# A change to a kernel

A Trainium2 kernel in Tile. Each change is traced through the code before it is run; then its result is given, and at the end why.

## The inputs

The reference program's inputs, by name, type and shape:

~~~text
x: float32 [4, 256, 256]
itok_BxS_13_99985: int32 [4, 256]
ctx_2048: float32 [4, 256, 256]
itok_BxS_0_1023: int32 [4, 256]
mask_BxSx4224_bf0: bool [4, 256, 528]
L0_ffn_gate_w: float32 [256, 768]
L0_ffn_up_w: float32 [256, 768]
L0_ffn_down_w: float32 [768, 256]
L0_ffn_gate_scale: float32 [768]
L0_ffn_up_scale: float32 [768]
L0_ffn_down_scale: float32 [256]
L1_ffn_w1: float32 [704, 256]
L1_ffn_w2: float32 [256, 704]
L1_ffn_w3: float32 [704, 256]
L2_xattn_wq: float32 [256, 256]
L2_xattn_wk: float32 [256, 256]
L2_xattn_wv: float32 [256, 256]
L2_xattn_wo: float32 [256, 256]
L2_ffn_gate_w: float32 [1024, 256]
L2_ffn_gate_b: float32 [1024]
L2_ffn_val_w: float32 [1024, 256]
L2_ffn_val_b: float32 [1024]
L2_ffn_out_w: float32 [256, 1024]
L2_ffn_out_b: float32 [256]
L3_xattn_W_kvc: float32 [256, 64]
L3_xattn_W_dq: float32 [256, 96]
L3_xattn_W_uq: float32 [96, 2048]
L3_xattn_W_qr: float32 [96, 1024]
L3_xattn_W_uk: float32 [64, 2048]
L3_xattn_W_kr: float32 [64, 64]
L3_xattn_W_uv: float32 [64, 2048]
L3_xattn_W_o: float32 [2048, 256]
L3_ffn_gate_w: float32 [256, 64]
L3_ffn_gate_proj_w: float32 [64, 256, 96]
L3_ffn_up_proj_w: float32 [64, 256, 96]
L3_ffn_down_proj_w: float32 [64, 96, 256]
~~~

## The kernel

This version passes the check below.

~~~python
from contextlib import ExitStack
import numpy as np
import concourse.bacc as bacc
import concourse.bass as bass
import concourse.tile as tile
from concourse import mybir
from concourse._compat import with_exitstack
from concourse.bass_utils import run_bass_kernel_spmd
from concourse.masks import make_identity
F32 = mybir.dt.float32
BF16 = mybir.dt.bfloat16
I32 = mybir.dt.int32
AF = mybir.ActivationFunctionType
ALU = mybir.AluOpType
AX = mybir.AxisListType
P = 128
B, S, D = 4, 256, 256
NTOK = B * S
NT = NTOK // P
CH = 512
NCH = NTOK // CH
TPC = CH // P
LN_EPS = 1e-5
QEPS = 1e-5
ROUND = 1.5 * 2.0**23
E0, VOCAB_PER_E0 = 4, 12500 // 4
I0 = 768
H1, DH1 = 8, 32
I1 = 704
I2 = 1024
H3, HD3, R3, QC3, KVC3, LOOKBACK = 16, 128, 64, 96, 64, 8
NEG = 1e30
E3, I3, K3 = 64, 96, 8
GU_GROUP, DN_GROUP = 4, 8
CAP = 192
RPP = 2 * CAP // P
NROWS = E3 * CAP
def chunks_of(n):
    return [(i, min(P, n - i)) for i in range(0, n, P)]
@with_exitstack
def model(ctx: ExitStack, tc: tile.TileContext, a: dict, out: bass.AP):
    nc = tc.nc
    PSUM = bass.MemoryType.PSUM
    const = ctx.enter_context(tc.tile_pool(name="const", bufs=1))
    stage = ctx.enter_context(tc.tile_pool(name="stage", bufs=8))
    psum = ctx.enter_context(tc.tile_pool(name="psum", bufs=2, space=PSUM))
    small = ctx.enter_context(tc.tile_pool(name="small", bufs=6))
    acts = ctx.enter_context(tc.tile_pool(name="acts", bufs=2))
    dram = ctx.enter_context(tc.tile_pool(name="dram", bufs=1, space=bass.MemoryType.DRAM))
    def ps_mm(shape, name):
        return psum.tile(shape, F32, tag="mm", name=name, bufs=4)
    def ps_tp(shape, name, dtype=F32):
        return psum.tile(shape, dtype, tag="tp", name=name, bufs=2)
    def ps_acc(shape, name):
        return psum.tile(shape, F32, tag="acc", name=name, bufs=2)
    def staged(parts, cols, name):
        t = stage.tile([P, 2048], F32, tag="stg", name=name)
        return t[:parts, :cols]
    def act2(shape, name, dtype=F32):
        return acts.tile(shape, dtype, tag="act2", name=name, bufs=12)
    def act4(shape, name):
        return acts.tile(shape, F32, tag="act4", name=name, bufs=8)
    def scal(n, name):
        return small.tile([P, n], F32, tag=f"s{n}", name=name)
    xb = [const.tile([P, 2, D], F32, tag=f"x{b}", name=f"x{b}") for b in range(B)]
    def x_t(t):
        return xb[t // 2][:, t % 2, :]
    for b in range(B):
        nc.sync.dma_start(xb[b], a["x"][b].rearrange("(h p) d -> p h d", p=P))
    ctxT = const.tile([P, 2, NTOK], F32, tag="ctxT", name="ctxT")
    nc.scalar.dma_start(ctxT, a["ctxT"].rearrange("(c p) r -> p c r", p=P))
    ids = const.tile([P, 2 * NT], I32, tag="ids", name="ids")
    nc.sync.dma_start(ids, a["ids"])
    ident = const.tile([P, P], F32, tag="ident", name="ident")
    make_identity(nc, ident)
    identb = const.tile([P, P], BF16, tag="identb", name="identb")
    nc.vector.tensor_copy(identb, ident)
    ones = const.tile([P, P], F32, tag="ones", name="ones")
    nc.gpsimd.memset(ones, 1.0)
    mhalf = const.tile([P, 1], F32, tag="mhalf", name="mhalf")
    nc.gpsimd.memset(mhalf, -0.5)
    w0 = []
    for name in ("w0_gate", "w0_up"):
        t = staged(P, 2 * I0, name)
        nc.sync.dma_start(
            t.rearrange("p (c i) -> p c i", c=2), a[name].rearrange("(c p) i -> p c i", p=P)
        )
        w0.append(t)
    t = staged(P, 6 * D, "w0_down")
    nc.sync.dma_start(
        t.rearrange("p (c d) -> p c d", c=6), a["w0_down"].rearrange("(c p) d -> p c d", p=P)
    )
    w0.append(t)
    sc0 = const.tile([P, 12], F32, tag="sc0", name="sc0")
    nc.sync.dma_start(sc0, a["w0_scales"])
    def row_bcast(name, n):
        t = const.tile([P, n], F32, tag=name, name=name)
        nc.sync.dma_start(t, a[name].partition_broadcast(P))
        return t
    dsc0 = row_bcast("w0_dscale", D)
    cx = const.tile([P, NT, D], F32, tag="cx", name="cx")
    nc.sync.dma_start(cx, a["ctx"].rearrange("b (h p) d -> p (b h) d", p=P))
    def layernorm(t):
        st = small.tile([P, 6], F32, tag="bst", name="bst")
        nc.vector.bn_stats(st, x_t(t))
        mv = scal(2, "mv")
        nc.vector.bn_aggr(mv, st)
        rstd = scal(1, "rstd")
        nc.gpsimd.tensor_scalar(rstd, mv[:, 1:2], LN_EPS, None, ALU.add)
        nc.gpsimd.tensor_tensor(rstd, rstd, mhalf, ALU.pow)
        h = acts.tile([P, D], F32, tag="h", name="h", bufs=4)
        nc.vector.tensor_scalar(h, x_t(t), mv[:, 0:1], rstd, ALU.subtract, ALU.mult)
        return h
    def ln_transposed(c):
        hT = act4([P, 2, CH], "hT")
        for k in range(TPC):
            h = layernorm(c * TPC + k)
            tp = ps_tp([P, 2, P], "tp_h")
            for dc in range(2):
                nc.tensor.transpose(tp[:, dc, :], h[:, dc * P : (dc + 1) * P], ident)
            nc.scalar.copy(hT[:, :, k * P : (k + 1) * P], tp)
        return hT
    def add_to_x(t, y):
        nc.vector.tensor_add(x_t(t), y, x_t(t))
    def softmax_rows(e, s, rows, scale):
        nb = scal(rows, "nb")
        nc.vector.tensor_reduce(nb, s, AX.X, ALU.max, negate=True)
        if scale != 1.0:
            nc.gpsimd.tensor_scalar(nb, nb, scale, None, ALU.mult)
        tot = scal(rows, "tot")
        for r in range(rows):
            nc.scalar.activation(
                e[:, r, :], s[:, r, :], AF.Exp, bias=nb[:, r : r + 1], scale=scale,
                accum_out=tot[:, r : r + 1],
            )
        inv = scal(rows, "inv")
        nc.vector.reciprocal(inv, tot)
        for r in range(rows):
            nc.vector.tensor_scalar_mul(e[:, r, :], e[:, r, :], inv[:, r : r + 1])
    def fp8_round(w):
        m = act4(w.shape, "q8")
        nc.vector.tensor_scalar(
            m.bitcast(I32), w.bitcast(I32), 0x7F800000, None, ALU.bitwise_and
        )
        nc.vector.tensor_scalar(m, m, 2.0**-6, 1.5 * 2.0**20, ALU.max, ALU.mult)
        nc.vector.tensor_add(w, w, m)
        nc.vector.tensor_sub(w, w, m)
        nc.vector.tensor_scalar(m, w, 1.1 * 2.0**119, 0.0, ALU.mult, ALU.mult)
        nc.gpsimd.tensor_add(w, w, m)
    def ternary(parts, n_weights, name):
        ab = scal(len(parts), name + "_ab")
        nc.gpsimd.memset(ab, 0.0)
        for k, (w, _) in enumerate(parts):
            nc.vector.tensor_reduce(
                ab[: w.shape[0], k : k + 1], w, AX.X, ALU.add, apply_absolute_value=True
            )
        ps = ps_acc([P, len(parts)], "ps_ab")
        nc.tensor.matmul(ps, ones, ab, start=True, stop=True)
        mean = const.tile([P, 1], F32, tag=name + "_m", name=name + "_m")
        nc.vector.tensor_reduce(mean, ps, AX.X, ALU.add)
        nc.vector.tensor_scalar(mean, mean, 1.0 / n_weights, QEPS, ALU.mult, ALU.max)
        inv = scal(1, name + "_i")
        nc.vector.reciprocal(inv, mean)
        for w, q in parts:
            r = inv[: w.shape[0]]
            nc.vector.tensor_scalar(w, w, r, 1.0, ALU.mult, ALU.min)
            nc.vector.tensor_scalar(w, w, -1.0, ROUND, ALU.max, ALU.add)
            nc.vector.tensor_scalar(q, w, ROUND, None, ALU.subtract)
        return mean
    def quantise(src, n, c_w):
        am = scal(1, "am")
        nc.vector.tensor_reduce(am, src, AX.X, ALU.max, apply_absolute_value=True)
        nc.vector.tensor_scalar(am, am, QEPS, None, ALU.max)
        s = scal(1, "qs")
        nc.vector.reciprocal(s, am)
        nc.vector.tensor_scalar(s, s, 127.0, None, ALU.mult)
        big = act4([P, n], "qbig")
        nc.vector.tensor_scalar(big, src, s, ROUND, ALU.mult, ALU.add)
        q = act2([P, n], "q", BF16)
        nc.vector.tensor_scalar(q, big, ROUND, None, ALU.subtract)
        back = []
        for c in c_w:
            k = scal(1, "qb")
            nc.vector.tensor_scalar(k, am, c, 1.0 / 127.0, ALU.mult, ALU.mult)
            back.append(k)
        return q, back
    def transposed_bf16(q, n):
        cs = chunks_of(n)
        tp = ps_tp([P, len(cs), P], "tp_q", BF16)
        qT = act2([P, len(cs), P], "qT", BF16)
        for k, (o, w) in enumerate(cs):
            nc.tensor.transpose(tp[:w, k, :], q[:, o : o + w], identb)
        full = n // P
        nc.scalar.copy(qT[:, :full, :], tp[:, :full, :])
        if n % P:
            nc.scalar.copy(qT[: n % P, full, :], tp[: n % P, full, :])
        return qT
    idf = const.tile([P, 2 * NT], F32, tag="idf", name="idf")
    nc.vector.tensor_copy(idf, ids)
    emask = const.tile([P, E0, NT], F32, tag="emask", name="emask")
    for e in range(E0):
        lo, hi = float(e * VOCAB_PER_E0), float((e + 1) * VOCAB_PER_E0)
        m = emask[:, e, :]
        if e == 0:
            nc.vector.tensor_scalar(m, idf[:, :NT], hi, None, ALU.is_lt)
        elif e == E0 - 1:
            nc.vector.tensor_scalar(m, idf[:, :NT], lo, None, ALU.is_ge)
        else:
            below = scal(NT, "below")
            nc.vector.tensor_scalar(below, idf[:, :NT], hi, None, ALU.is_lt)
            nc.vector.scalar_tensor_tensor(m, idf[:, :NT], lo, below, ALU.is_ge, ALU.mult)
    def ctx_rows(dc, b, o, n):
        return ctxT[:, dc, b * S + o : b * S + o + n]
    for c in range(NCH):
        hT = ln_transposed(c)
        for e in range(E0):
            gu = act4([P, 2, CH], "gu0")
            for fc in range(2):
                ps = ps_mm([P, CH], "ps_p")
                for dc in range(2):
                    nc.tensor.matmul(
                        ps, ctx_rows(dc, e, fc * P, P), hT[:, dc, :],
                        start=dc == 0, stop=dc == 1,
                    )
                g = act2([P, CH], "g0")
                nc.scalar.activation(g, ps, AF.Silu)
                nc.vector.tensor_mul(gu[:, fc, :], ps, g)
            for k in range(TPC):
                t = c * TPC + k
                y = ps_acc([P, D], "ps_y")
                for fc in range(2):
                    nc.tensor.matmul(
                        y, gu[:, fc, k * P : (k + 1) * P], ctx_rows(fc, e, 0, D),
                        start=fc == 0, stop=fc == 1,
                    )
                nc.vector.scalar_tensor_tensor(
                    x_t(t), y, emask[:, e, t : t + 1], x_t(t), ALU.mult, ALU.add
                )
    for w in w0:
        for half in range(2):
            n = w.shape[1] // 2
            fp8_round(w[:, half * n : (half + 1) * n])
    wg0 = w0[0].rearrange("p (c i) -> p c i", c=2)
    wu0 = w0[1].rearrange("p (c i) -> p c i", c=2)
    wd0 = w0[2].rearrange("p (c d) -> p c d", c=6)
    st1 = []
    for name in ("w1_1", "w1_3"):
        t = staged(P, 2 * I1, name)
        nc.sync.dma_start(
            t.rearrange("p (c i) -> p c i", c=2), a[name].rearrange("(c p) i -> p c i", p=P)
        )
        st1.append(t)
    t = staged(P, 6 * D, "w1_2")
    nc.sync.dma_start(
        t[:, : 5 * D].rearrange("p (c d) -> p c d", c=5),
        a["w1_2"][: 5 * P].rearrange("(c p) d -> p c d", p=P),
    )
    nc.sync.dma_start(t[: I1 - 5 * P, 5 * D :], a["w1_2"][5 * P :])
    st1.append(t)
    for c in range(NCH):
        hT = ln_transposed(c)
        fuse = [act4([P, 2, CH], "fuse") for _ in range(3)]
        for ic in range(6):
            pg, pu = ps_mm([P, CH], "ps_g"), ps_mm([P, CH], "ps_u")
            for ps, w in ((pg, wg0), (pu, wu0)):
                for dc in range(2):
                    nc.tensor.matmul(
                        ps, w[:, dc, ic * P : (ic + 1) * P], hT[:, dc, :],
                        start=dc == 0, stop=dc == 1,
                    )
            g = act2([P, CH], "g1")
            nc.scalar.activation(g, pg, AF.Silu, scale=sc0[:, ic : ic + 1])
            nc.vector.scalar_tensor_tensor(
                fuse[ic // 2][:, ic % 2, :], pu, sc0[:, 6 + ic : 7 + ic], g, ALU.mult, ALU.mult
            )
        for k in range(TPC):
            y = ps_acc([P, D], "ps_y")
            for ic in range(6):
                nc.tensor.matmul(
                    y, fuse[ic // 2][:, ic % 2, k * P : (k + 1) * P], wd0[:, ic, :],
                    start=ic == 0, stop=ic == 5,
                )
            ys = acts.tile([P, D], F32, tag="ys", name="ys", bufs=2)
            nc.vector.tensor_mul(ys, y, dsc0)
            nc.gpsimd.tensor_add(x_t(c * TPC + k), ys, x_t(c * TPC + k))
    q1 = [const.tile([P, 2 * I1], BF16, tag=f"q1{k}", name=f"q1{k}") for k in range(2)]
    q12 = const.tile([P, 6 * D], BF16, tag="q12", name="q12")
    mean1 = [ternary([(st1[k], q1[k])], I1 * D, f"t1{k}") for k in range(2)]
    lastp = I1 - 5 * P
    mean12 = ternary(
        [(st1[2][:, : 5 * D], q12[:, : 5 * D]), (st1[2][:lastp, 5 * D :], q12[:lastp, 5 * D :])],
        I1 * D, "t12",
    )
    w2x = {}
    w2_all = staged(P, 8 * D, "w2_all").rearrange("p (w c e) -> p w c e", w=4, c=2)
    for k, name in enumerate(("w2_q", "w2_k", "w2_v", "w2_o")):
        w2x[name] = w2_all[:, k]
        nc.sync.dma_start(w2x[name], a[name].rearrange("(c p) e -> p c e", p=P))
    st2 = []
    for name, c in (("w2_gate", 2), ("w2_val", 2), ("w2_out", 8)):
        t = staged(P, 2 * I2, name)
        nc.sync.dma_start(
            t.rearrange("p (c i) -> p c i", c=c), a[name].rearrange("(c p) i -> p c i", p=P)
        )
        st2.append(t)
    b2g, b2v, b2o = row_bcast("b2_gate", I2), row_bcast("b2_val", I2), row_bcast("b2_out", D)
    for t in range(NT):
        b, half = t // 2, t % 2
        h = layernorm(t)
        o = ps_acc([P, S], "ps_o")
        for j in range(P // DH1):
            r = slice(j * DH1, (j + 1) * DH1)
            s = ps_mm([P, 2, S], "ps_s")
            for mt in range(2):
                nc.tensor.matmul(
                    s[:, mt, :], h[r, mt * P : (mt + 1) * P], cx[r, t, :], start=True, stop=True
                )
            e = act2([P, 2, S], "e1")
            softmax_rows(e, s, 2, DH1**-0.5)
            tp = ps_tp([P, 2, S], "tp_e")
            for n in range(2):
                for mt in range(2):
                    nc.tensor.transpose(
                        tp[:, n, mt * P : (mt + 1) * P], e[:, mt, n * P : (n + 1) * P], ident
                    )
            eT = act2([P, 2, S], "eT1")
            nc.scalar.copy(eT, tp)
            for n in range(2):
                nc.tensor.matmul(
                    o[r, :], ctx_rows(n, b, half * P + j * DH1, DH1), eT[:, n, :],
                    start=n == 0, stop=n == 1,
                )
        add_to_x(t, o)
    for t in range(NT):
        h = layernorm(t)
        q, (k1, k3) = quantise(h, D, mean1)
        qT = transposed_bf16(q, D)
        gv = []
        for w, n in ((q1[0], "g"), (q1[1], "u")):
            pair = []
            for nh in range(2):
                ps = ps_mm([P, I1 // 2], "ps_" + n)
                for dc in range(2):
                    o = dc * I1 + nh * (I1 // 2)
                    nc.tensor.matmul(
                        ps, qT[:, dc, :], w[:, o : o + I1 // 2], start=dc == 0, stop=dc == 1
                    )
                pair.append(ps)
            gv.append(pair)
        hh = act4([P, I1], "hh1")
        for nh in range(2):
            cols = slice(nh * (I1 // 2), (nh + 1) * (I1 // 2))
            g = act2([P, I1 // 2], "g2")
            nc.scalar.activation(g, gv[0][nh], AF.Silu, scale=k1)
            nc.vector.scalar_tensor_tensor(hh[:, cols], gv[1][nh], k3, g, ALU.mult, ALU.mult)
        q, (k2,) = quantise(hh, I1, [mean12])
        qT = transposed_bf16(q, I1)
        y = ps_acc([P, D], "ps_y")
        cs = chunks_of(I1)
        for k, (_, w) in enumerate(cs):
            nc.tensor.matmul(
                y, qT[:w, k, :], q12[:w, k * D : (k + 1) * D],
                start=k == 0, stop=k == len(cs) - 1,
            )
        nc.vector.scalar_tensor_tensor(x_t(t), y, k2, x_t(t), ALU.mult, ALU.add)
    q2 = [const.tile([P, 2 * I2], BF16, tag=f"q2{k}", name=f"q2{k}") for k in range(3)]
    mean2 = [ternary([(st2[k], q2[k])], I2 * D, f"t2{k}") for k in range(3)]
    w3 = {}
    for name, cols in (("w3_kvc", KVC3), ("w3_dq", QC3)):
        w3[name] = const.tile([P, 2, cols], F32, tag=name, name=name)
        nc.sync.dma_start(w3[name], a[name].rearrange("(c p) e -> p c e", p=P))
    for name in ("w3_kr", "w3_krot"):
        w3[name] = const.tile([KVC3, R3], F32, tag=name, name=name)
        nc.sync.dma_start(w3[name], a[name])
    rope = const.tile([P, 2, S], F32, tag="rope", name="rope")
    nc.sync.dma_start(rope[KVC3:, :, :], a["rope"])
    wq3 = staged(QC3, H3 * P, "wq3").rearrange("c (h k) -> c h k", h=H3)
    nc.sync.dma_start(wq3[:, :, KVC3:], a["w3_qr"].rearrange("c (h r) -> c h r", h=H3))
    wrot3 = const.tile([QC3, H3, R3], F32, tag="wrot3", name="wrot3")
    nc.sync.dma_start(wrot3, a["w3_qrot"].rearrange("c (h r) -> c h r", h=H3))
    uqT = staged(P, H3 * QC3, "w3_uqT").rearrange("p (h c) -> p h c", h=H3)
    nc.sync.dma_start(uqT, a["w3_uqT"])
    kv_st = staged(P, 2 * H3 * KVC3, "w3_ukvT")
    ukT = kv_st[:, : H3 * KVC3].rearrange("p (h c) -> p h c", h=H3)
    uvT = kv_st[:, H3 * KVC3 :].rearrange("p (h c) -> p h c", h=H3)
    nc.sync.dma_start(ukT, a["w3_ukT"])
    nc.sync.dma_start(uvT, a["w3_uvT"])
    wo3 = []
    for k in range(2):
        t = staged(P, 8 * D, f"w3_o{k}").rearrange("p (h e) -> p h e", h=8)
        nc.sync.dma_start(
            t, a["w3_o"][k * 8 * HD3 : (k + 1) * 8 * HD3].rearrange("(h p) e -> p h e", p=HD3)
        )
        wo3.append(t)
    gate3 = const.tile([P, 2, E3], F32, tag="gate3", name="gate3")
    nc.sync.dma_start(gate3, a["w3_gate"].rearrange("(c p) e -> p c e", p=P))
    for c in range(NCH):
        hT = ln_transposed(c)
        qk = []
        for name in ("w2_q", "w2_k"):
            dst = act4([P, 2, CH], name + "T")
            for ec in range(2):
                ps = ps_mm([P, CH], "ps_qk")
                for dc in range(2):
                    nc.tensor.matmul(
                        ps, w2x[name][:, dc, ec * P : (ec + 1) * P], hT[:, dc, :],
                        start=dc == 0, stop=dc == 1,
                    )
                nc.scalar.copy(dst[:, ec, :], ps)
            qk.append(dst)
        qT, kT = qk
        vn = act4([P, TPC, D], "vn")
        for k in range(TPC):
            ps = ps_acc([P, D], "ps_v")
            for dc in range(2):
                nc.tensor.matmul(
                    ps, hT[:, dc, k * P : (k + 1) * P], w2x["w2_v"][:, dc, :],
                    start=dc == 0, stop=dc == 1,
                )
            nc.vector.tensor_copy(vn[:, k, :], ps)
        for bb in range(CH // S):
            b, o = c * (CH // S) + bb, bb * S
            eT = act4([P, 4, S], "eT2")
            for qt in range(2):
                s = ps_mm([P, 1, 2 * S], "ps_s2")
                for half in range(2):
                    for ec in range(2):
                        keys = kT[:, ec, o : o + S] if half else ctx_rows(ec, b, 0, S)
                        nc.tensor.matmul(
                            s[:, 0, half * S : (half + 1) * S],
                            qT[:, ec, o + qt * P : o + (qt + 1) * P], keys,
                            start=ec == 0, stop=ec == 1,
                        )
                e = act2([P, 1, 2 * S], "e2")
                softmax_rows(e, s, 1, D**-0.5)
                tp = ps_tp([P, 4, P], "tp_e2")
                for kc in range(4):
                    nc.tensor.transpose(tp[:, kc, :], e[:, 0, kc * P : (kc + 1) * P], ident)
                nc.scalar.copy(eT[:, :, qt * P : (qt + 1) * P], tp)
            po = ps_mm([P, 2, S], "ps_oT")
            for ec in range(2):
                for kc in range(4):
                    v = cx[:, 2 * b + kc, :] if kc < 2 else vn[:, 2 * bb + kc - 2, :]
                    nc.tensor.matmul(
                        po[:, ec, :], v[:, ec * P : (ec + 1) * P], eT[:, kc, :],
                        start=kc == 0, stop=kc == 3,
                    )
            oT = act2([P, 2, S], "oT")
            nc.vector.tensor_copy(oT, po)
            for qt in range(2):
                y = ps_acc([P, D], "ps_y")
                for ec in range(2):
                    nc.tensor.matmul(
                        y, oT[:, ec, qt * P : (qt + 1) * P], w2x["w2_o"][:, ec, :],
                        start=ec == 0, stop=ec == 1,
                    )
                add_to_x(2 * b + qt, y)
    for t in range(NT):
        h = layernorm(t)
        q, (kg, kv) = quantise(h, D, mean2[:2])
        qT = transposed_bf16(q, D)
        hh = act4([P, I2], "hh2")
        for nh in range(2):
            cols = slice(nh * CH, (nh + 1) * CH)
            pre = []
            for w, k, bias in ((q2[0], kg, b2g), (q2[1], kv, b2v)):
                ps = ps_mm([P, CH], "ps_gv")
                for dc in range(2):
                    o = dc * I2 + nh * CH
                    nc.tensor.matmul(
                        ps, qT[:, dc, :], w[:, o : o + CH], start=dc == 0, stop=dc == 1
                    )
                g = act2([P, CH], "g3")
                nc.vector.scalar_tensor_tensor(g, ps, k, bias[:, cols], ALU.mult, ALU.add)
                pre.append(g)
            nc.scalar.activation(pre[0], pre[0], AF.Silu)
            nc.gpsimd.tensor_mul(hh[:, cols], pre[0], pre[1])
        q, (ko,) = quantise(hh, I2, mean2[2:])
        qT = transposed_bf16(q, I2)
        y = ps_acc([P, D], "ps_y")
        for k in range(8):
            nc.tensor.matmul(
                y, qT[:, k, :], q2[2][:, k * D : (k + 1) * D], start=k == 0, stop=k == 7
            )
        ys = acts.tile([P, D], F32, tag="ys", name="ys", bufs=2)
        nc.vector.scalar_tensor_tensor(ys, y, ko, b2o, ALU.mult, ALU.add)
        nc.gpsimd.tensor_add(x_t(t), ys, x_t(t))
    for g in range(2):
        ps = ps_mm([QC3, 8, KVC3], "ps_A")
        for k in range(8):
            nc.tensor.matmul(
                ps[:, k, :], uqT[:, g * 8 + k, :], ukT[:, g * 8 + k, :], start=True, stop=True
            )
        nc.vector.tensor_copy(wq3[:, g * 8 : (g + 1) * 8, :KVC3], ps)
    bo3 = staged(P, H3 // 2 * D, "bo3").rearrange("p (h e) -> p h e", h=H3 // 2)
    for hp in range(H3 // 2):
        ps = ps_acc([P, D], "ps_B")
        for k in range(2):
            hd = 2 * hp + k
            nc.tensor.matmul(
                ps[k * KVC3 : (k + 1) * KVC3, :], uvT[:, hd, :], wo3[hd // 8][:, hd % 8, :],
                start=True, stop=True,
            )
        nc.scalar.copy(bo3[:, hp, :], ps)
    kcat = const.tile([P, NTOK], F32, tag="kcat", name="kcat")
    kvc = const.tile([P, NT, KVC3], F32, tag="kvc", name="kvc")
    lat, rot = slice(0, KVC3), slice(KVC3, P)
    def rotated(dst, raw, turned):
        parts = []
        for k, src in enumerate((raw, turned)):
            t = act2([P, CH // S, S], "rt")
            nc.vector.tensor_mul(
                t[rot],
                src[rot, :].rearrange("p (b s) -> p b s", s=S),
                rope[rot, k, :].unsqueeze(1).to_broadcast([R3, CH // S, S]),
            )
            parts.append(t)
        nc.gpsimd.tensor_add(dst.rearrange("p (b s) -> p b s", s=S), parts[0][rot], parts[1][rot])
    for c in range(NCH):
        cols = slice(c * CH, (c + 1) * CH)
        ps = ps_mm([P, CH], "ps_kv")
        for dc in range(2):
            nc.tensor.matmul(
                ps[lat, :], w3["w3_kvc"][:, dc, :], ctxT[:, dc, cols], start=dc == 0, stop=dc == 1
            )
        nc.scalar.copy(kcat[lat, cols], ps[lat, :])
        raw, turned = ps_mm([P, CH], "ps_kr"), ps_mm([P, CH], "ps_kt")
        nc.tensor.matmul(raw[rot, :], w3["w3_kr"], kcat[lat, cols], start=True, stop=True)
        nc.tensor.matmul(turned[rot, :], w3["w3_krot"], kcat[lat, cols], start=True, stop=True)
        rotated(kcat[rot, cols], raw, turned)
    for t in range(NT):
        ps = ps_acc([P, KVC3], "ps_kvc")
        for dc in range(2):
            nc.tensor.matmul(
                ps, ctxT[:, dc, t * P : (t + 1) * P], w3["w3_kvc"][:, dc, :],
                start=dc == 0, stop=dc == 1,
            )
        nc.vector.tensor_copy(kvc[:, t, :], ps)
    kpos_i = const.tile([P, S], I32, tag="kpos_i", name="kpos_i")
    nc.gpsimd.iota(kpos_i, pattern=[[1, S]], base=0, channel_multiplier=0)
    kpos = const.tile([P, S], F32, tag="kpos", name="kpos")
    nc.vector.tensor_copy(kpos, kpos_i)
    wmask = staged(P, NT * S, "wmask").rearrange("p (t k) -> p t k", t=NT)
    for t in range(NT):
        d = acts.tile([P, S], F32, tag="ys", name="d", bufs=2)
        nc.vector.tensor_scalar(d, kpos, idf[:, NT + t : NT + t + 1], None, ALU.subtract)
        m = wmask[:, t, :]
        nc.vector.tensor_scalar(m, d, 0.0, None, ALU.is_le)
        nc.vector.scalar_tensor_tensor(m, d, float(-LOOKBACK), m, ALU.is_ge, ALU.mult)
        nc.vector.tensor_scalar(m, m, 1.0, NEG, ALU.subtract, ALU.mult)
    for c in range(NCH):
        hT = ln_transposed(c)
        ps = ps_mm([QC3, CH], "ps_qc")
        for dc in range(2):
            nc.tensor.matmul(
                ps, w3["w3_dq"][:, dc, :], hT[:, dc, :], start=dc == 0, stop=dc == 1
            )
        qc = act2([QC3, CH], "qc")
        nc.scalar.copy(qc, ps)
        uT = [act4([P, 2, CH], "uT") for _ in range(H3 // 4)]
        for hd in range(H3):
            raw, turned = ps_mm([P, CH], "ps_q"), ps_mm([P, CH], "ps_qt")
            nc.tensor.matmul(raw, wq3[:, hd, :], qc, start=True, stop=True)
            nc.tensor.matmul(turned[rot, :], wrot3[:, hd, :], qc, start=True, stop=True)
            qcat = act2([P, CH], "qcat")
            nc.scalar.copy(qcat[lat, :], raw[lat, :])
            rotated(qcat[rot, :], raw, turned)
            ur = slice((hd % 2) * KVC3, (hd % 2 + 1) * KVC3)
            for bb in range(CH // S):
                b, o = c * (CH // S) + bb, bb * S
                s = ps_mm([P, 2, S], "ps_s3")
                for qt in range(2):
                    nc.tensor.matmul(
                        s[:, qt, :], qcat[:, o + qt * P : o + (qt + 1) * P],
                        kcat[:, b * S : (b + 1) * S], start=True, stop=True,
                    )
                e = act2([P, 2, S], "e3")
                nc.vector.scalar_tensor_tensor(
                    e, s, (HD3 + R3) ** -0.5, wmask[:, 2 * b : 2 * b + 2, :], ALU.mult, ALU.add
                )
                softmax_rows(e, e, 2, 1.0)
                tp = ps_tp([P, 2, S], "tp_e3")
                for kc in range(2):
                    for qt in range(2):
                        nc.tensor.transpose(
                            tp[:, kc, qt * P : (qt + 1) * P], e[:, qt, kc * P : (kc + 1) * P], ident
                        )
                eT = act2([P, 2, S], "eT3")
                nc.scalar.copy(eT, tp)
                pu = ps_acc([P, S], "ps_u3")
                for kc in range(2):
                    nc.tensor.matmul(
                        pu[ur, :], kvc[:, 2 * b + kc, :], eT[:, kc, :], start=kc == 0, stop=kc == 1
                    )
                nc.scalar.copy(uT[hd // 4][ur, hd // 2 % 2, o : o + S], pu[ur, :])
        for k in range(TPC):
            y = ps_acc([P, D], "ps_y")
            for hp in range(H3 // 2):
                nc.tensor.matmul(
                    y, uT[hp // 2][:, hp % 2, k * P : (k + 1) * P], bo3[:, hp, :],
                    start=hp == 0, stop=hp == H3 // 2 - 1,
                )
            add_to_x(c * TPC + k, y)
    hs = dram.tile([NROWS, D], F32, tag="hs", name="hs")
    ysd = dram.tile([NROWS + 1, D], F32, tag="ysd", name="ysd")
    zero = staged(P, 2048, "zero")
    nc.gpsimd.memset(zero, 0.0)
    n_zero = NROWS * D // (P * 2048)
    for k in range(n_zero):
        r = NROWS // n_zero
        nc.sync.dma_start(
            hs[k * r : (k + 1) * r, :].rearrange("(p j) d -> p (j d)", p=P), zero
        )
    nc.sync.dma_start(ysd[NROWS:, :], zero[:1, :D])
    tri = const.tile([P, P], BF16, tag="tri", name="tri")
    nc.gpsimd.memset(tri, 1.0)
    nc.gpsimd.affine_select(
        out=tri, in_=tri, pattern=[[1, P]], compare_op=ALU.is_gt, fill=0.0, base=0,
        channel_multiplier=-1,
    )
    onesb = const.tile([P, P], BF16, tag="onesb", name="onesb")
    nc.gpsimd.memset(onesb, 1.0)
    first_i = const.tile([P, E3], I32, tag="first_i", name="first_i")
    nc.gpsimd.iota(first_i, pattern=[[-CAP, E3]], base=NROWS, channel_multiplier=0)
    first = const.tile([P, E3], F32, tag="first", name="first")
    nc.vector.tensor_copy(first, first_i)
    sel = const.tile([P, NT, E3], BF16, tag="sel", name="sel")
    rwo = const.tile([P, NT, E3], F32, tag="rwo", name="rwo")
    w8 = const.tile([P, NT, K3], F32, tag="w8", name="w8")
    slots = const.tile([P, NT, K3], I32, tag="slots", name="slots")
    over = const.tile([P, NT], F32, tag="over", name="over")
    hTs, scatters = [], []
    for c in range(NCH):
        hT = act4([P, 2, CH], "hT")
        hTs.append(hT)
        for k in range(TPC):
            t = c * TPC + k
            h = layernorm(t)
            tp = ps_tp([P, 2, P], "tp_h")
            for dc in range(2):
                nc.tensor.transpose(tp[:, dc, :], h[:, dc * P : (dc + 1) * P], ident)
            nc.scalar.copy(hT[:, :, k * P : (k + 1) * P], tp)
            ps = ps_acc([P, E3], "ps_l")
            for dc in range(2):
                nc.tensor.matmul(
                    ps, hT[:, dc, k * P : (k + 1) * P], gate3[:, dc, :],
                    start=dc == 0, stop=dc == 1,
                )
            lg = acts.tile([P, E3], F32, tag="lg", name="lg", bufs=2)
            nc.vector.tensor_copy(lg, ps)
            top = scal(K3, "top")
            nc.vector.max(top, lg)
            rest = acts.tile([P, E3], F32, tag="rest", name="rest", bufs=2)
            nc.vector.match_replace(rest, top, lg, -3.0e38)
            nc.vector.tensor_tensor(sel[:, t, :], rest, lg, ALU.not_equal)
            pos = ps_acc([P, E3], "ps_pos")
            for u in range(t + 1):
                nc.tensor.matmul(
                    pos, onesb if u < t else tri, sel[:, u, :], start=u == 0, stop=u == t
                )
            ok = acts.tile([P, E3], F32, tag="ok", name="ok", bufs=2)
            nc.vector.scalar_tensor_tensor(ok, pos, float(CAP), sel[:, t, :], ALU.is_lt, ALU.mult)
            v = acts.tile([P, E3], F32, tag="v", name="v", bufs=2)
            nc.vector.tensor_sub(v, first, pos)
            nc.vector.tensor_mul(v, v, ok)
            v8 = scal(K3, "v8")
            nc.vector.max(v8, v)
            nc.vector.tensor_scalar(
                slots[:, t, :], v8, -1.0, float(NROWS), ALU.mult, ALU.add
            )
            for j in range(K3):
                scatters.append(
                    nc.gpsimd.indirect_dma_start(
                        out=hs[:, :],
                        out_offset=bass.IndirectOffsetOnAxis(ap=slots[:, t, j : j + 1], axis=0),
                        in_=h, in_offset=None, bounds_check=NROWS - 1, oob_is_err=False,
                    )
                )
            nb = scal(1, "nb1")
            nc.vector.tensor_scalar(nb, top[:, 0:1], -1.0, None, ALU.mult)
            nc.scalar.activation(lg, lg, AF.Exp, bias=nb)
            nc.vector.tensor_mul(lg, lg, sel[:, t, :])
            tot = scal(1, "tot1")
            nc.vector.tensor_reduce(tot, lg, AX.X, ALU.add)
            nc.vector.reciprocal(tot, tot)
            nc.vector.tensor_scalar_mul(lg, lg, tot)
            nc.vector.tensor_mul(ok, lg, ok)
            nc.vector.tensor_sub(rwo[:, t, :], lg, ok)
            nc.vector.tensor_reduce(over[:, t : t + 1], rwo[:, t, :], AX.X, ALU.max)
            eq = act2([P, K3, E3], "eq")
            nc.vector.tensor_tensor(
                eq, v.unsqueeze(1).to_broadcast([P, K3, E3]),
                v8.unsqueeze(2).to_broadcast([P, K3, E3]), ALU.is_equal,
            )
            nc.vector.tensor_mul(eq, eq, ok.unsqueeze(1).to_broadcast([P, K3, E3]))
            nc.vector.tensor_reduce(w8[:, t, :], eq, AX.X, ALU.add)
    for p in range(E3 // 2):
        e = 2 * p
        if e % DN_GROUP == 0:
            dn = staged(I3, DN_GROUP * D, "dn").rearrange("p (e d) -> p e d", e=DN_GROUP)
            nc.sync.dma_start(dn, a["w3_dn"][:, e : e + DN_GROUP, :])
        if e % GU_GROUP == 0:
            gu = staged(P, GU_GROUP * 4 * I3, "gu3").rearrange("p (e k i) -> p e k i", e=GU_GROUP, k=4)
            nc.sync.dma_start(gu, a["w3_gu"][:, e : e + GU_GROUP, :, :])
        rows = slice(e * CAP, (e + 2) * CAP)
        hb = act4([P, RPP, D], "hb")
        ld = nc.sync.dma_start(
            hb.rearrange("p j d -> p (j d)"), hs[rows, :].rearrange("(p j) d -> p (j d)", p=P)
        )
        hbT = act4([P, 2, RPP, P], "hbT")
        for dc in range(2):
            tp = ps_tp([P, RPP, P], "tp_hb")
            for j in range(RPP):
                nc.tensor.transpose(tp[:, j, :], hb[:, j, dc * P : (dc + 1) * P], ident)
            (nc.vector.tensor_copy if dc else nc.scalar.copy)(hbT[:, dc], tp)
        pg, pu = ps_mm([I3, 2, RPP, P // 2], "ps_g3"), ps_mm([I3, 2, RPP, P // 2], "ps_u3")
        for k, ps in enumerate((pg, pu)):
            for i in range(2):
                for dc in range(2):
                    nc.tensor.matmul(
                        ps[:, i], gu[:, (e + i) % GU_GROUP, 2 * k + dc, :],
                        hbT[:, dc, :, i * (P // 2) : (i + 1) * (P // 2)],
                        start=dc == 0, stop=dc == 1,
                    )
        g = act2([I3, 2, RPP, P // 2], "g4")
        nc.scalar.activation(g, pg, AF.Silu)
        act = act2([I3, 2, RPP, P // 2], "act3")
        nc.vector.tensor_mul(act, pu, g)
        yb = act4([P, RPP, D], "yb")
        for js in ((0, 1), (2,)):
            y = ps_acc([P, len(js), D], "ps_y")
            for k, j in enumerate(js):
                for i in range(2):
                    nc.tensor.matmul(
                        y[i * (P // 2) : (i + 1) * (P // 2), k], act[:, i, j, :],
                        dn[:, (e + i) % DN_GROUP, :], start=True, stop=True,
                    )
            (nc.vector.tensor_copy if js[0] else nc.scalar.copy)(yb[:, js[0] : js[-1] + 1], y)
        nc.sync.dma_start(
            ysd[rows, :].rearrange("(p j) d -> p (j d)", p=P), yb.rearrange("p j d -> p (j d)")
        )
    ps = ps_acc([P, NT], "ps_over")
    nc.tensor.matmul(ps, ones, over, start=True, stop=True)
    left = scal(1, "left")
    nc.vector.tensor_reduce(left, ps, AX.X, ALU.add)
    left_i = small.tile([P, 1], I32, tag="left_i", name="left_i", bufs=1)
    nc.vector.tensor_scalar(left_i, left, 0.0, None, ALU.is_gt)
    rv = nc.values_load(left_i[0:1, 0:1], min_val=0, max_val=1)
    with tc.If(rv > 0):
        with tc.For_i(0, E3, 1) as e:
            dn = staged(I3, D, "dn")
            nc.sync.dma_start(dn, a["w3_dn"][:, bass.ds(e, 1), :].rearrange("p e d -> p (e d)"))
            gu = staged(P, 4 * I3, "gu3")
            nc.sync.dma_start(gu, a["w3_gu"][:, bass.ds(e, 1), :, :].rearrange("p e k i -> p (e k i)"))
            for c in range(NCH):
                pg, pu = ps_mm([I3, CH], "ps_g3"), ps_mm([I3, CH], "ps_u3")
                for k, ps in enumerate((pg, pu)):
                    for dc in range(2):
                        o = (2 * k + dc) * I3
                        nc.tensor.matmul(
                            ps, gu[:, o : o + I3], hTs[c][:, dc, :], start=dc == 0, stop=dc == 1
                        )
                g = act2([I3, CH], "g4")
                nc.scalar.activation(g, pg, AF.Silu)
                nc.vector.tensor_mul(g, pu, g)
                for k in range(TPC):
                    t = c * TPC + k
                    y = ps_acc([P, D], "ps_y")
                    nc.tensor.matmul(y, g[:, k * P : (k + 1) * P], dn, start=True, stop=True)
                    w = scal(1, "w_left")
                    nc.vector.tensor_copy(w, rwo[:, t, bass.ds(e, 1)])
                    nc.vector.scalar_tensor_tensor(x_t(t), y, w, x_t(t), ALU.mult, ALU.add)
    for t in range(NT):
        gat = staged(P, K3 * D, "gat")
        for j in range(K3):
            nc.gpsimd.indirect_dma_start(
                out=gat[:, j * D : (j + 1) * D], out_offset=None, in_=ysd[:, :],
                in_offset=bass.IndirectOffsetOnAxis(ap=slots[:, t, j : j + 1], axis=0),
                bounds_check=NROWS, oob_is_err=False,
            )
        for j in range(K3):
            nc.vector.scalar_tensor_tensor(
                x_t(t), gat[:, j * D : (j + 1) * D], w8[:, t, j : j + 1], x_t(t),
                ALU.mult, ALU.add,
            )
    finish(nc, xb, out)
def finish(nc, xb, out):
    for b in range(B):
        nc.sync.dma_start(out[b].rearrange("(h p) d -> p h d", p=P), xb[b])
def rope_tables():
    half = R3 // 2
    inv = (1.0 / np.float32(10000.0) ** (np.arange(half, dtype=np.float32) / np.float32(half)))
    ang = np.arange(S, dtype=np.float32)[None, :] * inv.astype(np.float32)[:, None]
    cos, sin = np.cos(ang), np.sin(ang)
    return np.stack(
        [np.concatenate([cos, cos]), np.concatenate([-sin, sin])], axis=1
    ).astype(np.float32)
def halves_swapped(w, n):
    r, c = w.shape
    return w.reshape(r, c // n, 2, n // 2)[:, :, ::-1].reshape(r, c)
def by_head_transposed(w, n_heads):
    return w.reshape(w.shape[0], n_heads, -1).transpose(2, 1, 0)
def laid_out(i):
    by_tile = lambda v: v.reshape(NT, P).T
    cols = lambda v: v.reshape(-1, P).T
    gu = np.stack([i["L3_ffn_gate_proj_w"], i["L3_ffn_up_proj_w"]])
    arrays = {
        "x": i["x"],
        "ctx": i["ctx_2048"],
        "ctxT": i["ctx_2048"].transpose(2, 0, 1).reshape(D, NTOK),
        "ids": np.concatenate([by_tile(i["itok_BxS_13_99985"]), by_tile(i["itok_BxS_0_1023"])], 1),
        "w0_gate": i["L0_ffn_gate_w"],
        "w0_up": i["L0_ffn_up_w"],
        "w0_down": i["L0_ffn_down_w"],
        "w0_scales": np.concatenate([cols(i["L0_ffn_gate_scale"]), cols(i["L0_ffn_up_scale"])], 1),
        "w0_dscale": i["L0_ffn_down_scale"],
        "w1_1": i["L1_ffn_w1"].T,
        "w1_3": i["L1_ffn_w3"].T,
        "w1_2": i["L1_ffn_w2"].T,
        "w2_q": i["L2_xattn_wq"].T,
        "w2_k": i["L2_xattn_wk"].T,
        "w2_v": i["L2_xattn_wv"].T,
        "w2_o": i["L2_xattn_wo"].T,
        "w2_gate": i["L2_ffn_gate_w"].T,
        "w2_val": i["L2_ffn_val_w"].T,
        "w2_out": i["L2_ffn_out_w"].T,
        "b2_gate": i["L2_ffn_gate_b"],
        "b2_val": i["L2_ffn_val_b"],
        "b2_out": i["L2_ffn_out_b"],
        "w3_kvc": i["L3_xattn_W_kvc"],
        "w3_dq": i["L3_xattn_W_dq"],
        "w3_kr": i["L3_xattn_W_kr"],
        "w3_krot": halves_swapped(i["L3_xattn_W_kr"], R3),
        "w3_qr": i["L3_xattn_W_qr"],
        "w3_qrot": halves_swapped(i["L3_xattn_W_qr"], R3),
        "w3_uqT": by_head_transposed(i["L3_xattn_W_uq"], H3),
        "w3_ukT": by_head_transposed(i["L3_xattn_W_uk"], H3),
        "w3_uvT": by_head_transposed(i["L3_xattn_W_uv"], H3),
        "w3_o": i["L3_xattn_W_o"],
        "w3_gate": i["L3_ffn_gate_w"],
        "w3_gu": gu.reshape(2, E3, 2, P, I3).transpose(3, 1, 0, 2, 4).reshape(P, E3, 4, I3),
        "w3_dn": i["L3_ffn_down_proj_w"].transpose(1, 0, 2),
        "rope": rope_tables(),
    }
    return {k: np.ascontiguousarray(v) for k, v in arrays.items()}
def kernel(**inputs):
    arrays = laid_out({k: np.asarray(v) for k, v in inputs.items()})
    nc = bacc.Bacc("TRN2", target_bir_lowering=False, num_devices=1)
    aps, in_map = {}, {}
    for name, v in arrays.items():
        in_map[f"in_{name}"] = v
        aps[name] = nc.dram_tensor(
            f"in_{name}", v.shape, mybir.dt.from_np(v.dtype), kind="ExternalInput"
        ).ap()
    out = nc.dram_tensor("out", (B, S, D), F32, kind="ExternalOutput").ap()
    with tile.TileContext(nc) as tc:
        model(tc, aps, out)
    r = run_bass_kernel_spmd(nc, [in_map], core_ids=[0])
    return r.results[0]["out"]
~~~

## The check

Each version is built for the chip and then run in the instruction-level simulator with its race detector on. The run must end, and the outputs must be finite and agree with the reference within bounds. A version can fail by a data race, a semaphore race, a deadlock, NaN or inf, wrong values, a read of memory that it has not written, or a refusal by the build. The simulator fills memory that was never written with NaN and refuses most reads of bytes that still belong to an earlier tile. Tile gives a tile its slot at its first write; tiles of one tag take their slots in the order in which the code first writes them, while other ready work may be reordered; a deadlock over slots is found when the kernel is built.

## Change 1, to the kernel above

~~~diff
--- before.py
+++ after.py
@@ -603,15 +603,9 @@
             add_to_x(c * TPC + k, y)
     hs = dram.tile([NROWS, D], F32, tag="hs", name="hs")
     ysd = dram.tile([NROWS + 1, D], F32, tag="ysd", name="ysd")
-    zero = staged(P, 2048, "zero")
+    zero = const.tile([1, D], F32, tag="zero", name="zero")
     nc.gpsimd.memset(zero, 0.0)
-    n_zero = NROWS * D // (P * 2048)
-    for k in range(n_zero):
-        r = NROWS // n_zero
-        nc.sync.dma_start(
-            hs[k * r : (k + 1) * r, :].rearrange("(p j) d -> p (j d)", p=P), zero
-        )
-    nc.sync.dma_start(ysd[NROWS:, :], zero[:1, :D])
+    nc.sync.dma_start(ysd[NROWS:, :], zero)
     tri = const.tile([P, P], BF16, tag="tri", name="tri")
     nc.gpsimd.memset(tri, 1.0)
     nc.gpsimd.affine_select(
@@ -629,7 +623,7 @@
     w8 = const.tile([P, NT, K3], F32, tag="w8", name="w8")
     slots = const.tile([P, NT, K3], I32, tag="slots", name="slots")
     over = const.tile([P, NT], F32, tag="over", name="over")
-    hTs, scatters = [], []
+    hTs, puts = [], []
     for c in range(NCH):
         hT = act4([P, 2, CH], "hT")
         hTs.append(hT)
@@ -669,13 +663,14 @@
                 slots[:, t, :], v8, -1.0, float(NROWS), ALU.mult, ALU.add
             )
             for j in range(K3):
-                scatters.append(
-                    nc.gpsimd.indirect_dma_start(
-                        out=hs[:, :],
-                        out_offset=bass.IndirectOffsetOnAxis(ap=slots[:, t, j : j + 1], axis=0),
-                        in_=h, in_offset=None, bounds_check=NROWS - 1, oob_is_err=False,
-                    )
-                )
+                put = nc.gpsimd.indirect_dma_start(
+                    out=hs[:, :],
+                    out_offset=bass.IndirectOffsetOnAxis(ap=slots[:, t, j : j + 1], axis=0),
+                    in_=h, in_offset=None, bounds_check=NROWS - 1, oob_is_err=False,
+                )
+                tc.declare_no_dep(put.ins, group="put", reason="distinct rows")
+                tc.add_to_no_dep_group("put", put.ins)
+                puts.append(put.ins)
             nb = scal(1, "nb1")
             nc.vector.tensor_scalar(nb, top[:, 0:1], -1.0, None, ALU.mult)
             nc.scalar.activation(lg, lg, AF.Exp, bias=nb)
@@ -707,6 +702,12 @@
         ld = nc.sync.dma_start(
             hb.rearrange("p j d -> p (j d)"), hs[rows, :].rearrange("(p j) d -> p (j d)", p=P)
         )
+        for put in puts:
+            tc.add_manual_dep(
+                ld.ins, put.name,
+                mybir.DependencyInfo(mybir.DependencyClass.Sync, mybir.DependencyReason.DATA),
+                reason="the table is whole",
+            )
         hbT = act4([P, 2, RPP, P], "hbT")
         for dc in range(2):
             tp = ps_tp([P, RPP, P], "tp_hb")
~~~

### Trace

1. The diff, hunk by hunk.
   - Hunk 1: `zero` moves from tag "stg" (`[P, 2048]`) to a const tile `[1, D]`. The loop that wrote all of `hs` is gone. The one-row write to `ysd[NROWS:, :]` stays.
   - Hunk 2: the list `scatters` becomes `puts`.
   - Hunk 3: each of the 64 indirect writes to `hs` gets `declare_no_dep` and `add_to_no_dep_group` for group "put". Its `.ins` is kept in `puts`.
   - Hunk 4: each of the 32 `ld` loads gets a Sync manual dependency on every put.

2. Space for the new const tile, per partition, padded to 32 bytes.
   - Const, loads up to `cx`: x 8192, ctxT 8192, ids 64, ident 512, identb 256, ones 512, mhalf 32, sc0 64, dscale 1024, cx 8192. That is 27040.
   - Const, onward to the biases: idf 64, emask 128, six means 192, q1 5632, q12 3072, biases 9216, q2 12288. Running total 57632.
   - Const, attention of layer 3: w3 1792, rope 2048, wrot3 4096, gate3 512, kcat 4096, kvc 2048, kpos pair 2048. Running total 74272.
   - Const, routing: tri and onesb 512, first pair 512, sel 1024, rwo 2048, w8 and slots 512, over 32. Running total 78912. The new zero adds 1024, giving 79936.
   - Stage: 8 * 8192 = 65536.
   - Acts: h 4096, ys 2048, act2 24576, act4 32768, the four routing tags 2048, in all 65536.
   - Small: bst, s1, s2 and s8 at 192 each, plus left_i 32, in all 800.
   - The sum is 211808 bytes. The Trainium skill's SBUF page gives about 208 KiB usable. That leaves about 1 KiB, so the tile fits on the printed sizes, though narrowly.

3. Operands of `zero`: `nc.gpsimd.memset(zero, 0.0)` writes partition 0, 256 fp32. The DMA moves that `[1, 256]` into row 12288 of `ysd`, which is `[NROWS + 1, D]`. Shapes agree, and Tile tracks memset before DMA. The row gathered for a dropped choice, slot NROWS, is still written.

4. Tag "stg" loses one allocation. Before, `zero` stood between `wmask` and the first `dn`. Now `dn` takes the next place among the 8 slots. Could a later first write wait on a tile that never ends? The attention tiles `wq3`, `uqT`, `kv_st`, `wo3`, `bo3` and `wmask` all have their last readers before the expert loop. Fewer allocations in the same order add no wait.

5. Names: the diff rewrites both uses of `scatters`, and no other use is printed. `puts` is created before the `c` loop, filled inside it, and read in the expert loop. `ld` was already bound.

6. Do two puts ever hit the same row? `v = first - pos` gives NROWS - 192e - pos for a chosen expert e with pos below 192, else 0 after `nc.vector.tensor_mul(v, v, ok)`. `slots` is NROWS - v8.
   - First trip, t = 0: token p choosing expert 0 first in order has pos 0, slot 0.
   - Middle trip, t = 4: `pos` adds four `onesb` products and one `tri`, so it counts all earlier tokens, and slots continue upward.
   - Last trip, t = 7: pos counts seven whole tiles plus the earlier partitions.
   - `tri` uses strict `is_gt`, so two tokens of one expert never share pos. Kept rows are distinct across all 64 puts.
   - A dropped choice has slot 12288, above `bounds_check=NROWS - 1`, so it writes nothing.
   The claim "distinct rows" holds by arithmetic, so puts need no mutual order. Whether a conservative detector reads `out=hs[:, :]` as the whole table is not decided by the printed lines.

7. Does a load still follow every put? The DMA page says DMAs are not ordered by queue and that the completion semaphore is the order. Hunk 4 supplies a Sync edge from `ld.ins` to each `put.name`, 64 for each of 32 loads. All puts are traced before p = 0, so the names exist. The edge direction, later instruction to earlier, matches `issue_after`. The ordering between puts and loads is covered by `for put in puts:`.

8. Do puts still wait for their own inputs? The group contains only puts. The writers of `slots[:, t, :]` and `h` are Vector instructions outside it, so those dependencies stay. The four-slot tag "h" is still released by its put readers.

9. Who writes the rows that `ld` reads? The removed loop had n_zero = 12288 * 256 / (128 * 2048) = 12. Each trip wrote r = 1024 rows, so all 12288 rows held zeros before the puts. After the change the only writers of `hs` are the puts.
   - Total choices: 1024 tokens * 8 = 8192 at most, fewer if any expert overflows 192.
   - Rows in `hs`: 64 * 192 = 12288.
   - So at least 4096 rows are unwritten whatever the routing. An average expert fills 128 of its 192 rows.

10. Are those rows read? At p = 0, `rows` is 0 to 384, and `hs[rows, :].rearrange("(p j) d -> p (j d)", p=P)` takes every row, three per partition. For an expert with 128 tokens, rows 128 to 191 sit on partitions 42 (its last two rows) to 63. At p = 16 the range is 6144 to 6528, at p = 31 it is 11904 to 12288. No count limits the load. By pigeonhole, at least one pair's load touches unwritten bytes, and with balanced routing nearly every one does. This happens on every schedule.

11. What follows the load? The NaN bytes would enter `hb`, then `nc.tensor.transpose(tp[:, j, :], ...)`, the matmuls, Silu and `yb`. If transpose moves data only, NaN remains in the columns of the unwritten rows, and `ysd` gets NaN in those same rows. The final gather uses only kept slots or row NROWS, so those rows would not be picked. If the transpose were computed as an arithmetic product, 0 * NaN would spread to kept rows. In either case the read of unwritten DRAM and NaN on the way come before any gather, and masking at the end does not undo them.

12. Weighing. Space, names, slot arithmetic and put-to-load order close. The certain fault is that `ld` reads at least 4096 rows of `hs` that nothing writes. It is met at the first load reaching such a row, ahead of the NaN it would carry into the matmuls. A whole-table view of the puts as a race is only possible. The forecast is a failure by reading never-written memory, with NaN on the way as its other likely appearance.

Verdict before the run: it reads memory that it has not written, or goes out of bounds (chance of passing: 14 in 100).

### Result

The version produced NaN or inf.

~~~text
NonfiniteError: hs_5809 has 41728 nan elements, 42.44791666666667%
~~~

## Trying a fix

Steps 9 and 10 found it. The 384 by 256 view that `ld` reads has 98304 elements. The 41728 NaN elements are 163 whole rows, 42.45 percent, that no put filled. Routing picks those rows, so all of `hs` needs zeros before every put.

~~~diff
--- before.py
+++ after.py
@@ -604,7 +604,15 @@
     hs = dram.tile([NROWS, D], F32, tag="hs", name="hs")
     ysd = dram.tile([NROWS + 1, D], F32, tag="ysd", name="ysd")
-    zero = const.tile([1, D], F32, tag="zero", name="zero")
+    zero = staged(P, 2048, "zero")
     nc.gpsimd.memset(zero, 0.0)
-    nc.sync.dma_start(ysd[NROWS:, :], zero)
+    n_zero = NROWS * D // (P * 2048)
+    blanks = []
+    for k in range(n_zero):
+        r = NROWS // n_zero
+        blank = nc.sync.dma_start(
+            hs[k * r : (k + 1) * r, :].rearrange("(p j) d -> p (j d)", p=P), zero
+        )
+        blanks.append(blank.ins)
+    nc.sync.dma_start(ysd[NROWS:, :], zero[:1, :D])
     tri = const.tile([P, P], BF16, tag="tri", name="tri")
     nc.gpsimd.memset(tri, 1.0)
@@ -671,4 +679,10 @@
                 tc.declare_no_dep(put.ins, group="put", reason="distinct rows")
                 tc.add_to_no_dep_group("put", put.ins)
+                for blank in blanks:
+                    tc.add_manual_dep(
+                        put.ins, blank.name,
+                        mybir.DependencyInfo(mybir.DependencyClass.Sync, mybir.DependencyReason.DATA),
+                        reason="zeros come first",
+                    )
                 puts.append(put.ins)
             nb = scal(1, "nb1")
~~~

Twelve writes of 1024 rows cover all 12288 rows. Each of the 64 puts waits for all twelve, and each load waits for all puts, so no read meets unwritten bytes and no zero lands over a token. `zero` takes back its old stage slot and frees 1024 const bytes. The risk left is a race detector that sees the unordered puts as overlapping over `hs[:, :]`, or a refusal of the 768 extra edges; both look less likely than a pass. Chance of passing: 82 in 100.

The patched version passed the check.

The run confirms that the patched version passes, race detector included; it was not run on a chip. The patch cures the fault: `ld` reads zeros where no put lands. It gives up the smaller `zero` and the dropped fill, but keeps the unordered puts. The need of the 768 added edges is not proven: the fill lies outside the put group. The printed code shows no other place to mend.

## Why change 1 failed

The rule comes from the check: memory that was never written holds NaN. So a load that takes whole blocks of a scatter table needs every row written first, whatever the later gather picks. In the passing kernel the `for k in range(n_zero)` loop protected these reads.

On a chip those rows would hold leftover bytes. The gather picks only kept slots or row NROWS, so harm depends on whether a transpose can spread a non-finite value. Not run.

The trace in hindsight. Steps 9 and 10 decided it, with the lost zero fill, 8192 choices against 12288 rows, and loads that take whole pairs.

Step 10 is false in "partition 42 (its last two rows)": partition 42 holds rows 126 to 128, so only its last row is unwritten. Step 12 holds in placing the fault at the load, ahead of the matmuls: the message finds the NaN in the `hs` data itself. Only the verdict's form differs: no refusal of unwritten memory is reported, but NaN, which step 12 gave as the other likely appearance.

The byte total in step 2 recounts to 211808. The patched version keeps the put group and passes with the race detector on, which answers step 6's doubt about the grouped puts for this check. Neither run settles step 11's doubt about transposes, which rested on "if".

To carry over. When a change removes the fill of a scatter table, count the rows the scatters can write against the rows each later load reads: under this check a load that takes whole blocks needs every row written, even if a later gather ignores the padding.
